# Masked attention readout followed by a ternary-weight quantised feed-forward block

A Trainium2 kernel in raw Bass, and a series of changes to it. Each change is traced through the code, then its result is given.

The kernel runs 32 tiles of 128 rows through a five-stage software pipeline: in step `s` the names `p`, `f`, `m`, `n` and `o` stand for tiles `s` to `s-4`, and 36 steps drain it. Each engine has its own instruction stream, with some steps written out, a `Fori` loop over groups of four, and a written-out tail. Sync loads and stores, the tensor engine does matmuls and transposes into five PSUM tensors, and the scalar, vector and gpsimd engines share norms, softmax, activations and rounding; `weights1` and `weights2` round the two weight matrices before steps 1 and 3. Buffers are fixed SBUF tensors, many with two or four slots chosen by tile number. Nearly every order between instructions, many within one engine included, comes from hand-written semaphores, most of which count tiles.

## The inputs

The reference program's inputs, by name, type and shape:

~~~text
x: float32 [32, 128, 512]
ctx_2048: float32 [32, 128, 512]
mask_BxS2_bk0: bool [32, 128]
L0_ffn_w1: float32 [2048, 512]
L0_ffn_b1: float32 [2048]
L0_ffn_ln_g: float32 [2048]
L0_ffn_ln_b: float32 [2048]
L0_ffn_w2: float32 [512, 2048]
L0_ffn_b2: float32 [512]
~~~

## The kernel

This version passes the check below.

~~~python
from contextlib import ExitStack
import numpy as np
import concourse.bass as bass
from concourse import mybir
ALU = mybir.AluOpType
ACT = mybir.ActivationFunctionType
F32 = mybir.dt.float32
BF16 = mybir.dt.bfloat16
F16 = mybir.dt.float16
U8 = mybir.dt.uint8
AX_X = mybir.AxisListType.X
P = 128
UNROLL = 4
STAGES = 5
EPS = 1e-5
CLIP = 1e-5
QMAX = 127.0
MASKED = 1e30
FLOOR = 1e28
HALF_OFFSET = 1536.0
ROUND = 1.5 * 2.0 ** 23
MAGIC = ROUND + float(0x6600)
PARTS = 6
class Tile:
    def __init__(self, turn, place):
        self.turn, self.place, self.fixed = turn, place, isinstance(turn, int)
    def number(self):
        return self.turn * UNROLL + self.place
    def slot(self, ring):
        return self.place % ring
    def done(self, n=1, m=None):
        return self.turn * (UNROLL * n) + (self.place * n + (n if m is None else m))
    def before(self, back, n=1):
        return self.turn * (UNROLL * n) + (self.place + 1 - back) * n
    def has(self, back):
        if self.fixed:
            return self.number() >= back
        assert self.place >= back - 1
        return True
    def landed(self, ring):
        return self.turn * (16 * UNROLL // ring) + 16 * (self.place // ring + 1)
    def landed_before(self, ring):
        return self.turn * (16 * UNROLL // ring) + 16 * (self.place // ring)
def build(nc, x_in, ctx_in, ctxT_in, mask_in, w1T_in, b1_in, g_in, b_in, w2T_in, b2_in, pick_in, out):
    NT, _, D = x_in.shape
    FF = w1T_in.shape[1]
    DC = D // P
    FC = FF // P
    HALF = FF // 2
    CH = 512
    SCALE = float(D) ** -0.5
    WN = D * FF
    WCOLS = WN // P
    WCH = 2048
    NWC = WCOLS // WCH
    assert NT % UNROLL == 0 and NT >= 2 * UNROLL and D == CH and FF == 4 * CH
    with ExitStack() as stack:
        def sb(name, shape, dt=F32):
            return stack.enter_context(nc.sbuf_tensor(name, shape, dt))
        def sem(name):
            return stack.enter_context(nc.semaphore(name))
        w1q = sb("w1q", [P, DC, FF], BF16)
        w2q = sb("w2q", [P, FC, D], BF16)
        w2raw = sb("w2raw", [P, WCOLS])
        gain = sb("gain", [P, FF])
        b2bc = sb("b2bc", [P, D])
        b1rows = sb("b1rows", [PARTS, FF], BF16)
        gbrows = sb("gbrows", [2 * PARTS, FF], BF16)
        pick = sb("pick", [2 * PARTS, 3])
        rawb = sb("rawb", [PARTS, FF])
        rawg = sb("rawg", [2 * PARTS, FF])
        ident = sb("ident", [P, P])
        ident_b = sb("ident_b", [P, P], BF16)
        ident_h = sb("ident_h", [P, P], F16)
        ones = sb("ones", [P, P])
        ones_b = sb("ones_b", [1, P], BF16)
        c_magic = sb("c_magic", [P, 1])
        c_less = sb("c_less", [P, 1])
        c_round = sb("c_round", [P, 1])
        c_neghalf = sb("c_neghalf", [P, 1])
        c_half = sb("c_half", [P, 1])
        wsum = sb("wsum", [P, 2, NWC])
        wtot = sb("wtot", [P, 2])
        wmean = sb("wmean", [P, 2])
        wscale = sb("wscale", [P, 2])
        w_half = sb("w_half", [P, 1])
        w_back = sb("w_back", [P, 1])
        w_out = sb("w_out", [P, 1])
        x = sb("x", [P, 4, D])
        ctx = sb("ctx", [P, 2, D])
        ctxT = sb("ctxT", [P, 2, DC, P])
        mask = sb("mask", [1, 2, P], U8)
        maskb = sb("maskb", [1, 2, P], BF16)
        xn = sb("xn", [P, 2, D])
        xnT = sb("xnT", [P, D])
        th = sb("th", [P, P])
        den = sb("den", [P, P])
        rden = sb("rden", [P, P])
        prob = sb("prob", [P, P])
        probT = sb("probT", [P, P])
        x1 = sb("x1", [P, 2, D])
        xc = sb("xc", [P, 2, D])
        x1b = sb("x1b", [P, 4, D])
        q1T = sb("q1T", [P, D], BF16)
        work = sb("work", [P, 4, FF])
        w1raw = work[:, :, :].rearrange("p a f -> p (a f)")
        hid = work[:, 0:2, :]
        yb = work[:, 2:4, :]
        q2T = sb("q2T", [P, FF], BF16)
        junk = sb("junk", [P, FF], BF16)
        outb = sb("outb", [P, 2, D])
        st1 = sb("st1", [P, 6])
        mv1 = sb("mv1", [P, 2])
        pv1 = sb("pv1", [P, 1])
        nm1 = sb("nm1", [P, 1])
        rs1 = sb("rs1", [P, 1])
        nmax = sb("nmax", [P, 1])
        nbias = sb("nbias", [P, 1])
        psum_p = sb("psum_p", [P, 1])
        psafe = sb("psafe", [P, 1])
        rsum = sb("rsum", [P, 1])
        st2 = sb("st2", [P, 6])
        mv2 = sb("mv2", [P, 2])
        nm2 = sb("nm2", [P, 1])
        pv2 = sb("pv2", [P, 1])
        rho = sb("rho", [P, 1])
        am1 = sb("am1", [P, 1])
        c1 = sb("c1", [P, 1])
        rc1 = sb("rc1", [P, 1])
        kq1 = sb("kq1", [P, 1])
        hinv = sb("hinv", [P, 2])
        back = sb("back", [P, 1])
        back_r = sb("back_r", [P, 1])
        bcols = sb("bcols", [P, PARTS], BF16)
        brows = sb("brows", [PARTS, P], BF16)
        gsum = sb("gsum", [P, 2])
        mstd = sb("mstd", [P, 2, 1])
        mstd_r = sb("mstd_r", [P, 2, 1])
        gcols = sb("gcols", [P, 2, PARTS], BF16)
        grows = sb("grows", [2 * PARTS, P], BF16)
        vsum = sb("vsum", [P, 1])
        ve = sb("ve", [P, 1])
        eve = sb("eve", [P, 2])
        ysum = sb("ysum", [P, 1])
        pk = sb("pk", [P, 1])
        kap = sb("kap", [P, 1])
        am2 = sb("am2", [P, 1])
        c2 = sb("c2", [P, 1])
        rc2 = sb("rc2", [P, 1])
        kq2 = sb("kq2", [P, 1])
        inv2 = sb("inv2", [P, 2])
        r0 = stack.enter_context(nc.psum_tensor("r0", [P, HALF], F32))
        r1 = stack.enter_context(nc.psum_tensor("r1", [P, HALF], F32))
        r2 = stack.enter_context(nc.psum_tensor("r2", [P, HALF], F32))
        ba = stack.enter_context(nc.psum_tensor("ba", [P, CH], F32))
        bb = stack.enter_context(nc.psum_tensor("bb", [P, CH], F32))
        z_ps = [r1, r0]
        c_ps = [r2, r1]
        t_ps = r2[:, :].bitcast(F16)
        acc = r0[:, 0:CH]
        xnT_ps = ba[:, :]
        probT_ps = ba[:, 0:P]
        q1T_ps = ba[:, 0:D // 2].bitcast(F16)
        brows_ps = ba[0:PARTS, 384:384 + P // 2].bitcast(BF16)
        score_ps = bb[:, 0:P]
        read_ps = bb[:, :]
        grows_ps = bb[0:2 * PARTS, 384:384 + P // 2].bitcast(BF16)
        tot_ps = ba[:, 0:2]
        s_w1 = sem("w1_landed"); s_w2 = sem("w2_landed"); s_gain = sem("gain_landed")
        s_b2 = sem("b2_landed"); s_rows = sem("rows_landed")
        s_const = sem("constants_set"); s_ident = sem("identities_set")
        s_wsum1 = sem("w1_sums"); s_wsum2 = sem("w2_sums")
        s_wtot = sem("weight_totals"); s_wall = sem("weight_sums_all"); s_wsc = sem("weight_scales")
        s_wmean = sem("weight_means"); s_wfac = sem("weight_factors")
        s_wr1 = sem("w1_rounded"); s_wc1 = sem("w1_clamped"); s_w1q = sem("w1_ready")
        s_wr2 = sem("w2_rounded"); s_wc2 = sem("w2_clamped"); s_w2q = sem("w2_ready")
        s_split = sem("row_split_steps")
        s_past = sem("waits_past")
        s_x = [sem(f"x_landed{i}") for i in range(4)]
        s_ctx = [sem(f"ctx_landed{i}") for i in range(2)]
        s_ctxT = [sem(f"ctxT_landed{i}") for i in range(2)]
        s_mask = [sem(f"mask_landed{i}") for i in range(2)]
        s_out = [sem(f"out_stored{i}") for i in range(2)]
        s_st1 = sem("x_stats"); s_mv1 = sem("x_mean_var"); s_pv1 = sem("x_var_eps")
        s_rs1 = sem("x_rstd"); s_xn = sem("xn_ready"); s_maskb = sem("mask_bias_ready")
        s_xnTp = sem("xn_transposed"); s_xnT = sem("xnT_ready"); s_score = sem("scores_ready")
        s_nmax = sem("row_max"); s_nb = sem("softmax_bias"); s_th = sem("softmax_tanh")
        s_den = sem("softmax_den"); s_rden = sem("softmax_rden"); s_prob = sem("probs_ready")
        s_psafe = sem("prob_sum_safe"); s_rsum = sem("prob_sum_inverse")
        s_pTp = sem("probs_transposed"); s_pT = sem("probT_ready"); s_read = sem("readout_ready")
        s_x1 = sem("x1_ready"); s_st2 = sem("x1_stats"); s_mv2 = sem("x1_mean_var")
        s_pv2 = sem("x1_var_eps"); s_rho = sem("rho_ready"); s_xc = sem("x1_centred")
        s_x1b = sem("x1_plus_b2"); s_am1 = sem("x1_absmax"); s_c1 = sem("q1_clip")
        s_rc1 = sem("q1_inverse"); s_kq1 = sem("q1_scale"); s_back = sem("b1_factor"); s_hinv = sem("z_scale")
        s_bsp = sem("b1_factor_parts"); s_q1 = sem("q1_ready")
        s_q1Tp = sem("q1_transposed"); s_q1T = sem("q1T_ready"); s_brow = sem("b1_rows_ready")
        s_z = sem("z_ready"); s_tz = sem("z_tanh"); s_silu = sem("silu_ready")
        s_gelu = sem("gelu_ready"); s_gm = sem("gelu_mean"); s_gv = sem("gelu_var_sum")
        s_gg = sem("gelu_gain"); s_ve = sem("gelu_var_eps"); s_std = sem("gelu_std")
        s_gsp = sem("norm_factor_parts"); s_eve = sem("gelu_eps_var_eps")
        s_growp = sem("norm_rows_transposed"); s_grow = sem("norm_rows_ready")
        s_c = sem("norm_offsets_ready"); s_y = sem("y_ready"); s_am2 = sem("y_absmax")
        s_ysq = sem("y_square_sum"); s_pk = sem("y_power"); s_kap = sem("kappa_ready")
        s_c2 = sem("q2_clip"); s_rc2 = sem("q2_inverse"); s_kq2 = sem("q2_scale"); s_q2 = sem("q2_ready")
        s_inv2 = sem("out_scale")
        s_q2Tp = sem("q2_transposed"); s_q2T = sem("q2T_ready"); s_acc = sem("acc_ready")
        s_o = sem("out_ready")
        SPLIT_STEPS = 16
        block = stack.enter_context(nc.Block())
        def settled(eng):
            eng.sem_inc(s_past, 1)
        def steps(eng, step, weights1=None, weights2=None):
            def tiles(turn, place):
                return [Tile(turn, place - k) for k in range(STAGES)]
            def peeled(s):
                return [t if 0 <= t.place < NT else None for t in tiles(0, s)]
            for s in range(UNROLL):
                if s == 1 and weights1 is not None:
                    weights1()
                if s == 3 and weights2 is not None:
                    weights2()
                step(*peeled(s))
            with eng.Fori(0, NT // UNROLL - 1) as turn:
                for u in range(UNROLL):
                    step(*tiles(turn, UNROLL + u))
            for s in range(NT, NT + STAGES - 1):
                step(*peeled(s))
        @block.sync
        def _(sp):
            def load_x(t):
                if t.has(4):
                    sp.wait_ge(s_x1, t.before(4))
                settled(sp)
                sp.dma_start(x[:, t.slot(4), :], x_in[t.number(), :, :]).then_inc(s_x[t.slot(4)], 16)
            def load_ctx(t):
                if t.has(2):
                    sp.wait_ge(s_score, t.before(2))
                settled(sp)
                sp.dma_start(ctxT[:, t.slot(2), :, :], ctxT_in[t.number(), :, :, :]).then_inc(s_ctxT[t.slot(2)], 16)
                if t.has(2):
                    sp.wait_ge(s_maskb, t.before(2))
                settled(sp)
                sp.dma_start(mask[:, t.slot(2), :], mask_in[t.number(), :, :]).then_inc(s_mask[t.slot(2)], 16)
                if t.has(2):
                    sp.wait_ge(s_read, t.before(2))
                settled(sp)
                sp.dma_start(ctx[:, t.slot(2), :], ctx_in[t.number(), :, :]).then_inc(s_ctx[t.slot(2)], 16)
            load_x(Tile(0, 0))
            load_x(Tile(0, 1))
            load_ctx(Tile(0, 0))
            sp.dma_start(work[:, :, :], w1T_in.rearrange("(c p) f -> p c f", p=P)).then_inc(s_w1, 16)
            for dst, src in ((rawb[:, :], b1_in.to_broadcast((PARTS, FF))), (rawg[0:PARTS, :], g_in.to_broadcast((PARTS, FF))),
                             (rawg[PARTS:2 * PARTS, :], b_in.to_broadcast((PARTS, FF))), (pick[:, :], pick_in)):
                sp.dma_start(dst, src).then_inc(s_rows, 16)
            sp.dma_start(b2bc[:, :], b2_in.to_broadcast((P, D))).then_inc(s_b2, 16)
            sp.dma_start(gain[:, :], g_in.to_broadcast((P, FF))).then_inc(s_gain, 16)
            sp.dma_start(w2raw[:, :].rearrange("p (c d) -> p c d", c=FC),
                         w2T_in.rearrange("(c p) d -> p c d", p=P)).then_inc(s_w2, 16)
            def store(t):
                sp.wait_ge(s_o, t.done())
                settled(sp)
                sp.dma_start(out[t.number(), :, :], outb[:, t.slot(2), :]).then_inc(s_out[t.slot(2)], 16)
            def step(p, f, m, n, o):
                if p is not None:
                    if not (p.fixed and p.place == 0):
                        load_ctx(p)
                    if not (p.fixed and p.place + 2 >= NT):
                        load_x(Tile(p.turn, p.place + 2))
                if o is not None:
                    store(o)
            def tiles(turn, place):
                return [Tile(turn, place - k) for k in range(STAGES)]
            for s in range(UNROLL):
                step(*[t if t.place >= 0 else None for t in tiles(0, s)])
            with sp.Fori(0, NT // UNROLL - 2) as turn:
                for u in range(UNROLL):
                    step(*tiles(turn, UNROLL + u))
            for s in range(NT - UNROLL, NT + STAGES - 1):
                step(*[t if 0 <= t.place < NT else None for t in tiles(0, s)])
            for i in range(2):
                sp.wait_ge(s_out[i], 16 * (NT // 2))
        @block.tensor
        def _(pe):
            def weight_total(k):
                pe.wait_ge(s_const, 1)
                pe.wait_ge(s_wtot, k + 1)
                if k:
                    pe.wait_ge(s_pT, 2)
                pe.matmul(tot_ps[:, k:k + 1], ones[:, :], wtot[:, k:k + 1], start=True, stop=True).then_inc(s_wall, 1)
            def step(p, f, m, n, o):
                if f is not None:
                    if f.fixed and f.place == 0:
                        pe.wait_ge(s_ident, 3)
                    pe.wait_ge(s_xn, f.done())
                    pe.wait_ge(s_pT, f.before(1))
                    if f.fixed and f.place in (0, 2):
                        pe.wait_ge(s_wsc, f.place // 2 + 1)
                    for c in range(DC):
                        mm = pe.transpose(xnT_ps[:, c * P:(c + 1) * P], xn[:, f.slot(2), c * P:(c + 1) * P], ident[:, :])
                    mm.then_inc(s_xnTp, 1)
                if o is not None:
                    pe.wait_ge(s_q2, o.done(2))
                    pe.wait_ge(s_y, o.done(2, 1))
                    q2 = yb[:, o.slot(2), :].bitcast(F16).rearrange("p (n h) -> p n h", h=2)
                    for c in range(FC):
                        mm = pe.transpose(t_ps[:, c * P:(c + 1) * P], q2[:, c * P:(c + 1) * P, 0], ident_h[:, :])
                        if c == FC // 2 - 1 or c == FC - 1:
                            mm.then_inc(s_q2Tp, 1)
                if n is not None:
                    pe.wait_ge(s_gsp, n.done(4))
                    pe.wait_ge(s_x1, n.done() if n.fixed and n.place + 1 == NT else n.done() + 1)
                    pe.transpose(grows_ps, gcols[:, :, :].rearrange("p a b -> p (a b)"), ident_b[:, :]).then_inc(s_growp, 1)
                def second(o, c0, c1):
                    for c in range(c0, c1):
                        mm = pe.matmul(acc, q2T[:, c * P:(c + 1) * P], w2q[:, c, :], start=(c == 0), stop=(c == FC - 1))
                    return mm
                if o is not None:
                    pe.wait_ge(s_q2T, o.done(2, 1))
                    if o.fixed or o.place == 0:
                        pe.wait_ge(s_w2q, NWC)
                    pe.wait_ge(s_silu, SILU_BEFORE(o))
                    second(o, 0, FC // 2)
                if n is not None:
                    pe.wait_ge(s_grow, n.done())
                    for h in range(2):
                        if h == 0:
                            if n.has(1):
                                pe.wait_ge(s_q2T, n.before(1, 2))
                        else:
                            pe.wait_ge(s_silu, SILU_FIRST(n))
                        for c in range(2):
                            f0 = h * HALF + c * CH
                            mm = pe.matmul(c_ps[h][:, c * CH:(c + 1) * CH], grows[:, :], gbrows[:, f0:f0 + CH],
                                           start=True, stop=True)
                        mm.then_inc(s_c, 1)
                if f is not None:
                    pe.wait_ge(s_ctxT[f.slot(2)], f.landed(2))
                    pe.wait_ge(s_maskb, f.done())
                    pe.wait_ge(s_xnT, f.done())
                    pe.wait_ge(s_x1, f.before(1))
                    if n is not None:
                        pe.wait_ge(s_grow, n.done())
                    pe.matmul(score_ps, ones_b[:, :], maskb[:, f.slot(2), :], start=True, stop=False)
                    for c in range(DC):
                        mm = pe.matmul(score_ps, xnT[:, c * P:(c + 1) * P], ctxT[:, f.slot(2), c, :],
                                       start=False, stop=(c == DC - 1))
                    mm.then_inc(s_score, 1)
                if o is not None:
                    pe.wait_ge(s_q2T, o.done(2))
                    second(o, FC // 2, FC).then_inc(s_acc, 1)
                if m is not None:
                    pe.wait_ge(s_q1, m.done())
                    pe.wait_ge(s_bsp, m.done(4))
                    if f is not None:
                        pe.wait_ge(s_xnT, f.done())
                    else:
                        pe.wait_ge(s_pT, m.done())
                    q1 = xc[:, m.slot(2), :].bitcast(F16).rearrange("p (n h) -> p n h", h=2)
                    for c in range(DC):
                        pe.transpose(q1T_ps[:, c * P:(c + 1) * P], q1[:, c * P:(c + 1) * P, 0], ident_h[:, :])
                    pe.transpose(brows_ps, bcols[:, :], ident_b[:, :]).then_inc(s_q1Tp, 1)
                def first(m, h):
                    for c in range(2):
                        f0 = h * HALF + c * CH
                        pe.matmul(z_ps[h][:, c * CH:(c + 1) * CH], brows[:, :], b1rows[:, f0:f0 + CH],
                                  start=True, stop=False)
                    for k in range(DC):
                        for c in range(2):
                            f0 = h * HALF + c * CH
                            mm = pe.matmul(z_ps[h][:, c * CH:(c + 1) * CH], q1T[:, k * P:(k + 1) * P],
                                           w1q[:, k, f0:f0 + CH], start=False, stop=(k == DC - 1))
                    mm.then_inc(s_z, 1)
                if m is not None:
                    if m.fixed and m.place == 0:
                        pe.wait_ge(s_w1q, NWC)
                        pe.wait_ge(s_split, SPLIT_STEPS)
                    pe.wait_ge(s_q1T, m.done())
                    pe.wait_ge(s_brow, m.done())
                    if n is not None:
                        pe.wait_ge(s_y, n.done(2))
                    first(m, 0)
                if f is not None:
                    pe.wait_ge(s_prob, f.done())
                    if m is not None:
                        pe.wait_ge(s_brow, m.done())
                        pe.wait_ge(s_q1T, m.done())
                    pe.transpose(probT_ps, prob[:, :], ident[:, :]).then_inc(s_pTp, 1)
                if m is not None:
                    if o is not None:
                        pe.wait_ge(s_o, o.done())
                    else:
                        pe.wait_ge(s_silu, m.before(1, 2))
                    first(m, 1)
                if f is not None:
                    pe.wait_ge(s_ctx[f.slot(2)], f.landed(2))
                    pe.wait_ge(s_pT, f.done())
                    pe.wait_ge(s_nmax, f.done())
                    pe.wait_ge(s_th, f.done())
                    pe.matmul(read_ps, probT[:, :], ctx[:, f.slot(2), :], start=True, stop=True).then_inc(s_read, 1)
            def SILU_BEFORE(o):
                return min(o.done(2) + 2, 2 * NT) if o.fixed else o.done(2) + 2
            def SILU_FIRST(n):
                return n.done(2, 1)
            steps(pe, step, lambda: weight_total(0), lambda: weight_total(1))
        @block.scalar
        def _(act):
            def to_bf16(raw, dst, clamped, ready):
                flat = dst[:, :, :].rearrange("p a b -> p (a b)")
                for c in range(NWC):
                    act.wait_ge(clamped, c + 1)
                    act.activation(flat[:, c * WCH:(c + 1) * WCH], raw[:, c * WCH:(c + 1) * WCH], ACT.Identity,
                                   bias=c_round[:, 0:1]).then_inc(ready, 1)
            def weights1():
                to_bf16(w1raw, w1q, s_wc1, s_w1q)
            def weights2():
                act.wait_ge(s_w2, 16)
                act.wait_ge(s_gv, 1)
                for c in range(NWC):
                    act.wait_ge(s_wsum2, c)
                    act.activation(junk[:, :], w2raw[:, c * WCH:(c + 1) * WCH], ACT.Abs,
                                   accum_out=wsum[:, 1, c:c + 1]).then_inc(s_wsum2, 1)
                to_bf16(w2raw, w2q, s_wc2, s_w2q)
            act.wait_ge(s_const, 1)
            def step(p, f, m, n, o):
                if f is not None:
                    act.wait_ge(s_xnTp, f.done())
                    act.wait_ge(s_score, f.before(1))
                    act.activation(xnT[:, :], xnT_ps, ACT.Copy).then_inc(s_xnT, 1)
                if n is not None:
                    act.wait_ge(s_growp, n.done())
                    act.wait_ge(s_c, n.before(1, 2))
                    act.activation(grows[:, :], grows_ps, ACT.Copy).then_inc(s_grow, 1)
                if f is not None:
                    act.wait_ge(s_score, f.done())
                    act.wait_ge(s_nb, f.done())
                    act.wait_ge(s_prob, f.before(1))
                    act.activation(th[:, :], score_ps, ACT.Tanh, bias=nbias[:, 0:1], scale=SCALE / 2).then_inc(s_th, 1)
                if n is not None:
                    act.wait_ge(s_y, n.done(2))
                    act.wait_ge(s_pk, n.before(1))
                    if n.fixed and n.place == 0:
                        act.wait_ge(s_wsum2, NWC)
                    act.activation(junk[:, :], yb[:, n.slot(2), :], ACT.Square, accum_out=ysum[:, 0:1]).then_inc(s_ysq, 1)
                if m is not None:
                    act.wait_ge(s_q1Tp, m.done())
                    act.wait_ge(s_z, m.before(1, 2))
                    act.activation(q1T[:, :], q1T_ps, ACT.Identity, bias=c_less[:, 0:1]).then_inc(s_q1T, 1)
                    act.activation(brows[:, :], brows_ps, ACT.Copy).then_inc(s_brow, 1)
                def tanh_z(m, h):
                    act.wait_ge(s_z, m.done(2, 1 + h))
                    act.wait_ge(s_hinv, m.done())
                    if h == 0 and m.has(2):
                        act.wait_ge(s_gg, m.before(2, 2))
                        act.wait_ge(s_gv, m.before(2))
                    act.activation(hid[:, m.slot(2), h * HALF:(h + 1) * HALF], z_ps[h][:, :], ACT.Tanh,
                                   scale=hinv[:, m.slot(2):m.slot(2) + 1]).then_inc(s_tz, 1)
                if m is not None:
                    tanh_z(m, 0)
                if f is not None:
                    act.wait_ge(s_pTp, f.done())
                    act.wait_ge(s_read, f.before(1))
                    act.activation(probT[:, :], probT_ps, ACT.Copy).then_inc(s_pT, 1)
                if m is not None:
                    tanh_z(m, 1)
                    for h in range(2):
                        hh = hid[:, m.slot(2), h * HALF:(h + 1) * HALF]
                        act.wait_ge(s_silu, m.done(2, 1 + h))
                        act.wait_ge(s_gm, m.before(1))
                        act.activation(hh, hh, ACT.Gelu, scale=hinv[:, m.slot(2):m.slot(2) + 1],
                                       accum_out=gsum[:, h:h + 1]).then_inc(s_gelu, 1)
                if f is not None:
                    act.wait_ge(s_xc, f.done())
                    act.wait_ge(s_am1, f.done())
                    act.wait_ge(s_kq1, f.done())
                    act.activation(xc[:, f.slot(2), :], xc[:, f.slot(2), :], ACT.Identity, bias=c_magic[:, 0:1],
                                   scale=kq1[:, 0:1]).then_inc(s_q1, 1)
                if m is not None:
                    act.wait_ge(s_gm, m.done())
                    act.wait_ge(s_ve, m.before(1))
                    if n is not None:
                        act.wait_ge(s_ysq, n.done())
                    act.activation(junk[:, :], hid[:, m.slot(2), :], ACT.Square, bias=mstd[:, 0, 0:1],
                                   accum_out=vsum[:, 0:1]).then_inc(s_gv, 1)
            steps(act, step, weights1, weights2)
        @block.gpsimd
        def _(pool):
            pool.memset(ident[:, :], 0.0).then_inc(s_ident, 1)
            pool.wait_ge(s_ident, 1)
            pool.affine_select(out=ident[:, :], in_=ident[:, :], compare_op=ALU.not_equal, fill=1.0, base=0,
                               pattern=[[-1, P]], channel_multiplier=1).then_inc(s_ident, 1)
            for k, (tile, value) in enumerate(((c_magic, MAGIC), (c_less, -HALF_OFFSET), (c_round, -ROUND), (c_neghalf, -0.5),
                                (c_half, 0.5), (ones, 1.0))):
                mm = pool.memset(tile[:, :], value)
            pool.memset(ones_b[:, :], 1.0).then_inc(s_const, 1)
            def round_weights(raw, k, ready):
                pool.wait_ge(s_wsc, k + 1)
                for c in range(NWC):
                    ww = raw[:, c * WCH:(c + 1) * WCH]
                    pool.tensor_scalar(ww, ww, wscale[:, k:k + 1], ROUND, ALU.mult, ALU.add).then_inc(ready, 1)
            def weights1():
                round_weights(w1raw, 0, s_wr1)
                pool.wait_ge(s_gain, 16)
                pool.wait_ge(s_b2, 16)
            def weights2():
                round_weights(w2raw, 1, s_wr2)
            def step(p, f, m, n, o):
                if p is not None:
                    pool.wait_ge(s_mv1, p.done())
                    pool.wait_ge(s_xn, p.before(1))
                    settled(pool)
                    pool.tensor_scalar(pv1[:, :], mv1[:, 1:2], 1.0, EPS, ALU.mult, ALU.add).then_inc(s_pv1, 1)
                    pool.tensor_scalar(nm1[:, :], mv1[:, 0:1], -1.0, 0.0, ALU.mult, ALU.add).then_inc(s_pv1, 1)
                    pool.wait_ge(s_pv1, p.done(2))
                    pool.tensor_tensor(rs1[:, :], pv1[:, :], c_neghalf[:, :], ALU.pow).then_inc(s_rs1, 1)
                    pool.wait_ge(s_rs1, p.done())
                    if p.has(2):
                        pool.wait_ge(s_xnTp, p.before(2))
                    settled(pool)
                    pool.tensor_scalar(xn[:, p.slot(2), :], x[:, p.slot(4), :], nm1[:, 0:1], rs1[:, 0:1],
                                       ALU.add, ALU.mult).then_inc(s_xn, 1)
                    pool.wait_ge(s_mask[p.slot(2)], p.landed(2))
                    if p.has(2):
                        pool.wait_ge(s_score, p.before(2))
                    settled(pool)
                    pool.tensor_scalar(maskb[:, p.slot(2), :], mask[:, p.slot(2), :], MASKED, -MASKED,
                                       ALU.mult, ALU.add).then_inc(s_maskb, 1)
                if n is not None:
                    pool.wait_ge(s_ysq, n.done())
                    pool.wait_ge(s_eve, n.done())
                    pool.wait_ge(s_kap, n.before(1))
                    settled(pool)
                    pool.tensor_scalar(pk[:, :], ysum[:, :], 1.0 / FF, eve[:, n.slot(2):n.slot(2) + 1],
                                       ALU.mult, ALU.add).then_inc(s_pk, 1)
                    pool.wait_ge(s_pk, n.done())
                    pool.wait_ge(s_kq2, n.before(1))
                    pool.tensor_tensor(kap[:, :], pk[:, :], c_neghalf[:, :], ALU.pow).then_inc(s_kap, 1)
                if f is not None:
                    pool.wait_ge(s_mv2, f.done())
                    settled(pool)
                    pool.tensor_scalar(nm2[:, :], mv2[:, 0:1], -1.0, 0.0, ALU.mult, ALU.add).then_inc(s_pv2, 1)
                    pool.tensor_scalar(pv2[:, :], mv2[:, 1:2], 1.0 + EPS, EPS * EPS, ALU.mult, ALU.add).then_inc(s_pv2, 1)
                    pool.wait_ge(s_pv2, f.done(2))
                    pool.wait_ge(s_q1Tp, f.before(2)) if f.has(2) else None
                    settled(pool)
                    pool.tensor_scalar(xc[:, f.slot(2), :], x1[:, f.slot(2), :], nm2[:, 0:1], 1.0,
                                       ALU.add, ALU.mult).then_inc(s_xc, 1)
                    pool.wait_ge(s_kq1, f.before(1))
                    pool.tensor_tensor(rho[:, :], pv2[:, :], c_neghalf[:, :], ALU.pow).then_inc(s_rho, 1)
                if n is not None:
                    pool.wait_ge(s_kq2, n.done())
                    pool.wait_ge(s_am2, n.done())
                    for h in range(2):
                        yy = yb[:, n.slot(2), h * HALF:(h + 1) * HALF]
                        settled(pool)
                        pool.tensor_scalar(yy, yy, kq2[:, 0:1], MAGIC, ALU.mult, ALU.add).then_inc(s_q2, 1)
                if f is not None:
                    if f.has(4):
                        pool.wait_ge(s_o, f.before(4))
                    pool.tensor_tensor(x1b[:, f.slot(4), :], x1[:, f.slot(2), :], b2bc[:, :], ALU.add).then_inc(s_x1b, 1)
                if m is not None:
                    for h in range(2):
                        pool.wait_ge(s_gelu, m.done(2, 1 + h))
                        if h == 0:
                            if m.has(2):
                                pool.wait_ge(s_q2Tp, m.before(2, 2))
                        pool.tensor_tensor(yb[:, m.slot(2), h * HALF:(h + 1) * HALF],
                                           hid[:, m.slot(2), h * HALF:(h + 1) * HALF],
                                           gain[:, h * HALF:(h + 1) * HALF], ALU.mult).then_inc(s_gg, 1)
                    pool.wait_ge(s_ve, m.done())
                    pool.wait_ge(s_gsp, m.before(1, 4))
                    pool.tensor_tensor(mstd[:, 1, :], ve[:, :], c_half[:, :], ALU.pow).then_inc(s_std, 1)
            steps(pool, step, weights1, weights2)
        @block.vector
        def _(dve):
            dve.wait_ge(s_ident, 2)
            dve.tensor_copy(ident_b[:, :], ident[:, :])
            dve.tensor_copy(ident_h[:, :], ident[:, :]).then_inc(s_ident, 1)
            def scale_of(k):
                dve.wait_ge(s_wall, k + 1)
                dve.tensor_scalar(wmean[:, k:k + 1], tot_ps[:, k:k + 1], 1.0 / WN, CLIP, ALU.mult, ALU.max).then_inc(s_wmean, 1)
                dve.wait_ge(s_wmean, k + 1)
                if k == 0:
                    dve.tensor_scalar(w_half[:, :], wmean[:, 0:1], 0.5 / QMAX, None, ALU.mult).then_inc(s_wfac, 1)
                else:
                    dve.tensor_scalar(w_out[:, :], wmean[:, 1:2], 1.0 / QMAX, None, ALU.mult).then_inc(s_wfac, 1)
                dve.reciprocal(wscale[:, k:k + 1], wmean[:, k:k + 1]).then_inc(s_wsc, 1)
            def clamp(raw, rounded, clamped):
                for c in range(NWC):
                    dve.wait_ge(rounded, c + 1)
                    ww = raw[:, c * WCH:(c + 1) * WCH]
                    dve.tensor_scalar(ww, ww, ROUND - 1.0, ROUND + 1.0, ALU.max, ALU.min).then_inc(clamped, 1)
            def split_rows():
                dve.wait_ge(s_rows, 64)
                done = 0
                def then(ins):
                    nonlocal done
                    done += 1
                    ins.then_inc(s_split, 1)
                    dve.wait_ge(s_split, done)
                for raw, rows, K in ((rawb[:, :], b1rows[:, :], PARTS), (rawg[:, :], gbrows[:, :], 2 * PARTS)):
                    part = q2T[0:K, :]
                    then(dve.tensor_copy(part, raw))
                    then(dve.tensor_scalar(rows, part, pick[0:K, 0:1], None, ALU.mult))
                    then(dve.tensor_tensor(raw, raw, part, ALU.subtract))
                    then(dve.tensor_copy(part, raw))
                    then(dve.scalar_tensor_tensor(out=rows, in0=part, scalar=pick[0:K, 1:2], in1=rows,
                                                  op0=ALU.mult, op1=ALU.add))
                    then(dve.tensor_tensor(raw, raw, part, ALU.subtract))
                    then(dve.tensor_copy(part, raw))
                    then(dve.scalar_tensor_tensor(out=rows, in0=part, scalar=pick[0:K, 2:3], in1=rows,
                                                  op0=ALU.mult, op1=ALU.add))
                assert done == SPLIT_STEPS
            def weights1():
                dve.wait_ge(s_w1, 16)
                for c in range(NWC):
                    dve.tensor_reduce(wsum[:, 0, c:c + 1], w1raw[:, c * WCH:(c + 1) * WCH], AX_X, ALU.add,
                                      apply_absolute_value=True).then_inc(s_wsum1, 1)
                dve.wait_ge(s_wsum1, NWC)
                dve.tensor_reduce(wtot[:, 0:1], wsum[:, 0, :], AX_X, ALU.add).then_inc(s_wtot, 1)
                scale_of(0)
                dve.wait_ge(s_wsc, 1)
                dve.tensor_scalar(w_back[:, :], wscale[:, 0:1], QMAX, None, ALU.mult).then_inc(s_wfac, 1)
                split_rows()
                clamp(w1raw, s_wr1, s_wc1)
            def weights2():
                dve.wait_ge(s_wsum2, NWC)
                dve.tensor_reduce(wtot[:, 1:2], wsum[:, 1, :], AX_X, ALU.add).then_inc(s_wtot, 1)
                scale_of(1)
                clamp(w2raw, s_wr2, s_wc2)
            def parts(v, rest, cols, done, at, first):
                q = len(v.shape) == 3
                pre = (slice(None), slice(None)) if q else (slice(None),)
                wide = lambda a, n: a.to_broadcast((P, 2, n) if q else (P, n))
                dve.tensor_copy(cols[pre + (slice(0, 3),)], wide(v, 3)).then_inc(done, 1)
                dve.wait_ge(done, at(1))
                dve.tensor_tensor(rest, v, cols[pre + (slice(0, 1),)], ALU.subtract).then_inc(done, 1)
                dve.wait_ge(done, at(2))
                dve.tensor_copy(cols[pre + (slice(3, 5),)], wide(rest, 2)).then_inc(done, 1)
                dve.wait_ge(done, at(3))
                dve.tensor_tensor(cols[pre + (slice(5, 6),)], rest, cols[pre + (slice(3, 4),)], ALU.subtract).then_inc(done, 1)
            def step(p, f, m, n, o):
                if o is not None:
                    dve.wait_ge(s_acc, o.before(1))
                    for h in range(2):
                        dve.wait_ge(s_q2Tp, o.done(2, 1 + h))
                        dve.tensor_scalar(q2T[:, h * HALF:(h + 1) * HALF], t_ps[:, h * HALF:(h + 1) * HALF],
                                          -HALF_OFFSET, None, ALU.add).then_inc(s_q2T, 1)
                if p is not None:
                    dve.wait_ge(s_x[p.slot(4)], p.landed(4))
                    dve.bn_stats(st1[:, :], x[:, p.slot(4), :]).then_inc(s_st1, 1)
                    dve.wait_ge(s_st1, p.done())
                    dve.wait_ge(s_pv1, p.before(1, 2))
                    settled(dve)
                    dve.bn_aggr(mv1[:, :], st1[:, :]).then_inc(s_mv1, 1)
                if n is not None:
                    dve.wait_ge(s_std, n.done())
                    dve.wait_ge(s_growp, n.before(1))
                    parts(mstd[:, :, :], mstd_r[:, :, :], gcols[:, :, :], s_gsp, lambda k: n.done(4, k), 0)
                    for h in range(2):
                        dve.wait_ge(s_gg, n.done(2, 1 + h))
                        dve.wait_ge(s_c, n.done(2, 1 + h))
                        yy = yb[:, n.slot(2), h * HALF:(h + 1) * HALF]
                        dve.tensor_tensor(yy, yy, c_ps[h][:, :], ALU.add).then_inc(s_y, 1)
                if f is not None:
                    dve.wait_ge(s_score, f.done())
                    dve.tensor_reduce(nmax[:, :], score_ps, AX_X, ALU.max, negate=True).then_inc(s_nmax, 1)
                    dve.wait_ge(s_nmax, f.done())
                    dve.wait_ge(s_th, f.before(1))
                    dve.tensor_scalar(nbias[:, :], nmax[:, :], FLOOR, SCALE / 2, ALU.min, ALU.mult).then_inc(s_nb, 1)
                if n is not None:
                    dve.wait_ge(s_y, n.done(2))
                    dve.tensor_reduce(am2[:, :], yb[:, n.slot(2), :], AX_X, ALU.max,
                                      apply_absolute_value=True).then_inc(s_am2, 1)
                if f is not None:
                    dve.wait_ge(s_th, f.done())
                    dve.tensor_scalar(den[:, :], th[:, :], -1.0, 1.0, ALU.mult, ALU.add).then_inc(s_den, 1)
                    dve.wait_ge(s_den, f.done())
                    dve.reciprocal(rden[:, :], den[:, :]).then_inc(s_rden, 1)
                    dve.wait_ge(s_rden, f.done())
                    dve.wait_ge(s_pTp, f.before(1))
                    dve.scalar_tensor_tensor(out=prob[:, :], in0=th[:, :], scalar=1.0, in1=rden[:, :], op0=ALU.add,
                                             op1=ALU.mult, accum_out=psum_p[:, 0:1]).then_inc(s_prob, 1)
                    dve.wait_ge(s_prob, f.done())
                    dve.tensor_scalar(psafe[:, :], psum_p[:, :], 0.5, None, ALU.max).then_inc(s_psafe, 1)
                    dve.wait_ge(s_psafe, f.done())
                    dve.reciprocal(rsum[:, :], psafe[:, :]).then_inc(s_rsum, 1)
                if o is not None:
                    dve.wait_ge(s_acc, o.done())
                    dve.wait_ge(s_x1b, o.done())
                    dve.wait_ge(s_inv2, o.done())
                    dve.wait_ge(s_out[o.slot(2)], o.landed_before(2))
                    dve.scalar_tensor_tensor(out=outb[:, o.slot(2), :], in0=acc, scalar=inv2[:, o.slot(2):o.slot(2) + 1],
                                             in1=x1b[:, o.slot(4), :], op0=ALU.mult, op1=ALU.add).then_inc(s_o, 1)
                if m is not None:
                    for h in range(2):
                        dve.wait_ge(s_tz, m.done(2, 1 + h))
                        hh = hid[:, m.slot(2), h * HALF:(h + 1) * HALF]
                        dve.scalar_tensor_tensor(out=hh, in0=hh, scalar=1.0, in1=z_ps[h][:, :], op0=ALU.add,
                                                 op1=ALU.mult).then_inc(s_silu, 1)
                if n is not None:
                    dve.wait_ge(s_am2, n.done())
                    dve.wait_ge(s_kap, n.done())
                    dve.tensor_scalar(c2[:, :], am2[:, :], kap[:, 0:1], CLIP, ALU.mult, ALU.max).then_inc(s_c2, 1)
                    dve.wait_ge(s_c2, n.done())
                    dve.reciprocal(rc2[:, :], c2[:, :]).then_inc(s_rc2, 1)
                    dve.wait_ge(s_rc2, n.done())
                    dve.wait_ge(s_q2, n.before(1, 2))
                    dve.tensor_scalar(kq2[:, :], rc2[:, :], kap[:, 0:1], QMAX, ALU.mult, ALU.mult).then_inc(s_kq2, 1)
                    dve.wait_ge(s_wfac, 3)
                    dve.tensor_scalar(inv2[:, n.slot(2):n.slot(2) + 1], c2[:, :], w_out[:, 0:1], None,
                                      ALU.mult).then_inc(s_inv2, 1)
                if f is not None:
                    dve.wait_ge(s_read, f.done())
                    dve.wait_ge(s_rsum, f.done())
                    if f.has(2):
                        dve.wait_ge(s_x1b, f.before(2))
                    dve.scalar_tensor_tensor(out=x1[:, f.slot(2), :], in0=read_ps, scalar=rsum[:, 0:1],
                                             in1=x[:, f.slot(4), :], op0=ALU.mult, op1=ALU.add).then_inc(s_x1, 1)
                    dve.wait_ge(s_x1, f.done())
                    dve.bn_stats(st2[:, :], x1[:, f.slot(2), :]).then_inc(s_st2, 1)
                    dve.wait_ge(s_st2, f.done())
                    dve.wait_ge(s_pv2, f.before(1, 2))
                    settled(dve)
                    dve.bn_aggr(mv2[:, :], st2[:, :]).then_inc(s_mv2, 1)
                if m is not None:
                    dve.wait_ge(s_gelu, m.done(2))
                    dve.wait_ge(s_gv, m.before(1))
                    dve.tensor_scalar(mstd[:, 0, :], gsum[:, 0:1], gsum[:, 1:2], -1.0 / FF, ALU.add, ALU.mult).then_inc(s_gm, 1)
                if f is not None:
                    dve.wait_ge(s_xc, f.done())
                    dve.tensor_reduce(am1[:, :], xc[:, f.slot(2), :], AX_X, ALU.max,
                                      apply_absolute_value=True).then_inc(s_am1, 1)
                    dve.wait_ge(s_am1, f.done())
                    dve.wait_ge(s_rho, f.done())
                    dve.tensor_scalar(c1[:, :], am1[:, :], rho[:, 0:1], CLIP, ALU.mult, ALU.max).then_inc(s_c1, 1)
                    dve.wait_ge(s_c1, f.done())
                    dve.reciprocal(rc1[:, :], c1[:, :]).then_inc(s_rc1, 1)
                    dve.wait_ge(s_rc1, f.done())
                    dve.wait_ge(s_q1, f.before(1))
                    dve.tensor_scalar(kq1[:, :], rc1[:, :], rho[:, 0:1], QMAX, ALU.mult, ALU.mult).then_inc(s_kq1, 1)
                    if f.has(2):
                        dve.wait_ge(s_gelu, f.before(2, 2))
                    dve.tensor_scalar(hinv[:, f.slot(2):f.slot(2) + 1], c1[:, :], w_half[:, 0:1], None,
                                      ALU.mult).then_inc(s_hinv, 1)
                    dve.tensor_scalar(back[:, :], rc1[:, :], w_back[:, 0:1], None, ALU.mult).then_inc(s_back, 1)
                    dve.wait_ge(s_back, f.done())
                    dve.wait_ge(s_q1Tp, f.before(1))
                    parts(back[:, :], back_r[:, :], bcols[:, :], s_bsp, lambda k: f.done(4, k), 0)
                if m is not None:
                    dve.wait_ge(s_gv, m.done())
                    dve.wait_ge(s_std, m.before(1))
                    dve.tensor_scalar(ve[:, :], vsum[:, :], 1.0 / FF, EPS, ALU.mult, ALU.add).then_inc(s_ve, 1)
                    dve.wait_ge(s_ve, m.done())
                    dve.tensor_scalar(eve[:, m.slot(2):m.slot(2) + 1], ve[:, :], EPS, None, ALU.mult).then_inc(s_eve, 1)
            steps(dve, step, weights1, weights2)
_OUT = ((32, 128, 512), "float32")
def kernel(**inputs):
    import concourse.bacc as _bacc
    from concourse.bass_utils import run_bass_kernel_spmd as _run
    nc = _bacc.Bacc("TRN2", target_bir_lowering=False, num_devices=1)
    ctx = np.asarray(inputs["ctx_2048"])
    B, M, D = ctx.shape
    FF = np.asarray(inputs["L0_ffn_w1"]).shape[0]
    pick = np.zeros((2 * PARTS, 3), np.float32)
    for r in range(2 * PARTS):
        pick[r, (0, 1, 2, 0, 1, 0)[r % PARTS]] = 1.0
    laid = {
        "x": inputs["x"],
        "ctx": ctx,
        "ctxT": ctx.reshape(B, M, D // P, P).transpose(0, 3, 2, 1),
        "mask": np.asarray(inputs["mask_BxS2_bk0"]).reshape(B, 1, M),
        "w1T": np.asarray(inputs["L0_ffn_w1"]).T,
        "b1": np.asarray(inputs["L0_ffn_b1"]).reshape(1, FF),
        "g": np.asarray(inputs["L0_ffn_ln_g"]).reshape(1, FF),
        "b": np.asarray(inputs["L0_ffn_ln_b"]).reshape(1, FF),
        "w2T": np.asarray(inputs["L0_ffn_w2"]).T,
        "b2": np.asarray(inputs["L0_ffn_b2"]).reshape(1, D),
        "pick": pick,
    }
    arrays, args = {}, []
    for name, a in laid.items():
        a = np.ascontiguousarray(a)
        arrays[f"in_{name}_dram"] = a
        args.append(nc.dram_tensor(f"in_{name}_dram", a.shape, mybir.dt.from_np(a.dtype), kind="ExternalInput").ap())
    args.append(nc.dram_tensor("out_0_dram", _OUT[0], F32, kind="ExternalOutput").ap())
    build(nc, *args)
    r = _run(nc, [arrays], core_ids=[0])
    return r.results[0]["out_0_dram"]
~~~

## The check

Each version is built for the chip and then run in the instruction-level simulator with its race detector on. The run must end, and the outputs must be finite and agree with the reference within bounds. A version can fail by a data race (a PSUM bank conflict among them), a semaphore race, a deadlock, NaN or inf, wrong values, a read of memory that it has not written, or a refusal by the build. The simulator fills memory that was never written with NaN and refuses most reads of bytes that still belong to an earlier tile.

## Change 1, to the kernel above

~~~diff
--- before.py
+++ after.py
@@ -175,7 +175,6 @@
         s_wr1 = sem("w1_rounded"); s_wc1 = sem("w1_clamped"); s_w1q = sem("w1_ready")
         s_wr2 = sem("w2_rounded"); s_wc2 = sem("w2_clamped"); s_w2q = sem("w2_ready")
         s_split = sem("row_split_steps")
-        s_past = sem("waits_past")
         s_x = [sem(f"x_landed{i}") for i in range(4)]
         s_ctx = [sem(f"ctx_landed{i}") for i in range(2)]
         s_ctxT = [sem(f"ctxT_landed{i}") for i in range(2)]
@@ -208,7 +207,7 @@
         SPLIT_STEPS = 16
         block = stack.enter_context(nc.Block())
         def settled(eng):
-            eng.sem_inc(s_past, 1)
+            eng.wait_ge(s_const, 1)
         def steps(eng, step, weights1=None, weights2=None):
             def tiles(turn, place):
                 return [Tile(turn, place - k) for k in range(STAGES)]
@@ -438,8 +437,6 @@
                 if n is not None:
                     act.wait_ge(s_y, n.done(2))
                     act.wait_ge(s_pk, n.before(1))
-                    if n.fixed and n.place == 0:
-                        act.wait_ge(s_wsum2, NWC)
                     act.activation(junk[:, :], yb[:, n.slot(2), :], ACT.Square, accum_out=ysum[:, 0:1]).then_inc(s_ysq, 1)
                 if m is not None:
                     act.wait_ge(s_q1Tp, m.done())
@@ -477,8 +474,6 @@
                 if m is not None:
                     act.wait_ge(s_gm, m.done())
                     act.wait_ge(s_ve, m.before(1))
-                    if n is not None:
-                        act.wait_ge(s_ysq, n.done())
                     act.activation(junk[:, :], hid[:, m.slot(2), :], ACT.Square, bias=mstd[:, 0, 0:1],
                                    accum_out=vsum[:, 0:1]).then_inc(s_gv, 1)
             steps(act, step, weights1, weights2)
@@ -768,7 +763,7 @@
         "x": inputs["x"],
         "ctx": ctx,
         "ctxT": ctx.reshape(B, M, D // P, P).transpose(0, 3, 2, 1),
-        "mask": np.asarray(inputs["mask_BxS2_bk0"]).reshape(B, 1, M),
+        "mask": np.asarray(inputs["mask_BxS2_bk0"]).view(np.uint8).reshape(B, 1, M),
         "w1T": np.asarray(inputs["L0_ffn_w1"]).T,
         "b1": np.asarray(inputs["L0_ffn_b1"]).reshape(1, FF),
         "g": np.asarray(inputs["L0_ffn_ln_g"]).reshape(1, FF),
~~~

The change drops `s_past`, makes `settled` a wait on `s_const`, removes the scalar engine's `s_wsum2` and `s_ysq` waits before its two `Square` activations, and passes the mask as a uint8 view. Two things are to be checked: whether successive writes of `junk` remain ordered by the waits that are left, and whether `s_const` reaches 1 without depending on any engine that waits in `settled`.

Only the scalar engine writes `junk`: the `Square` of `yb`, the `Square` of `hid`, and four `Abs`. In a step the `hid` write waits `s_gm`, which the vector engine raises behind `dve.wait_ge(s_kap, n.done())`; gpsimd raises `s_kap` behind `s_pk`, and that behind `pool.wait_ge(s_ysq, n.done())`. The next step's `yb` write waits `s_y`, which lies behind `s_std`, `s_ve` and `dve.wait_ge(s_gv, m.done())`. The `Abs` keep their `s_gv` and `s_wsum2` waits, and `to_bf16` then waits `s_wc2`, raised behind `dve.wait_ge(s_wsum2, NWC)`. These queues are strict FIFO (the Trainium skill, "PSUM — Partial Sum Buffer"), so each consecutive pair stays ordered.

`s_const` gets its one increment from gpsimd's memset of `ones_b`. The only wait ahead of it is `pool.wait_ge(s_ident, 1)`, met by gpsimd's first memset. Gpsimd calls `settled` only later, in `step`, so the sync and vector waits close no circle. No line waits on `s_past`, and a view that still reshapes to `(B, 1, M)` carries the same bytes.

Verdict: it passes the check.

Result: the version passed the check.

## Change 2, to the kernel above

~~~diff
--- before.py
+++ after.py
@@ -12,6 +12,7 @@
 P = 128
 UNROLL = 4
 STAGES = 5
+PEELED = 6
 EPS = 1e-5
 CLIP = 1e-5
 QMAX = 127.0
@@ -35,7 +36,7 @@
     def has(self, back):
         if self.fixed:
             return self.number() >= back
-        assert self.place >= back - 1
+        assert self.place >= back
         return True
     def landed(self, ring):
         return self.turn * (16 * UNROLL // ring) + 16 * (self.place // ring + 1)
@@ -214,16 +215,17 @@
                 return [Tile(turn, place - k) for k in range(STAGES)]
             def peeled(s):
                 return [t if 0 <= t.place < NT else None for t in tiles(0, s)]
-            for s in range(UNROLL):
+            for s in range(PEELED):
                 if s == 1 and weights1 is not None:
                     weights1()
                 if s == 3 and weights2 is not None:
                     weights2()
                 step(*peeled(s))
-            with eng.Fori(0, NT // UNROLL - 1) as turn:
+            turns = (NT - PEELED) // UNROLL
+            with eng.Fori(0, turns) as turn:
                 for u in range(UNROLL):
-                    step(*tiles(turn, UNROLL + u))
-            for s in range(NT, NT + STAGES - 1):
+                    step(*tiles(turn, PEELED + u))
+            for s in range(PEELED + turns * UNROLL, NT + STAGES - 1):
                 step(*peeled(s))
         @block.sync
         def _(sp):
@@ -268,15 +270,7 @@
                         load_x(Tile(p.turn, p.place + 2))
                 if o is not None:
                     store(o)
-            def tiles(turn, place):
-                return [Tile(turn, place - k) for k in range(STAGES)]
-            for s in range(UNROLL):
-                step(*[t if t.place >= 0 else None for t in tiles(0, s)])
-            with sp.Fori(0, NT // UNROLL - 2) as turn:
-                for u in range(UNROLL):
-                    step(*tiles(turn, UNROLL + u))
-            for s in range(NT - UNROLL, NT + STAGES - 1):
-                step(*[t if 0 <= t.place < NT else None for t in tiles(0, s)])
+            steps(sp, step)
             for i in range(2):
                 sp.wait_ge(s_out[i], 16 * (NT // 2))
         @block.tensor
@@ -316,7 +310,7 @@
                     return mm
                 if o is not None:
                     pe.wait_ge(s_q2T, o.done(2, 1))
-                    if o.fixed or o.place == 0:
+                    if o.fixed and o.place == 0:
                         pe.wait_ge(s_w2q, NWC)
                     pe.wait_ge(s_silu, SILU_BEFORE(o))
                     second(o, 0, FC // 2)
@@ -477,8 +471,6 @@
                 if m is not None:
                     act.wait_ge(s_gm, m.done())
                     act.wait_ge(s_ve, m.before(1))
-                    if n is not None:
-                        act.wait_ge(s_ysq, n.done())
                     act.activation(junk[:, :], hid[:, m.slot(2), :], ACT.Square, bias=mstd[:, 0, 0:1],
                                    accum_out=vsum[:, 0:1]).then_inc(s_gv, 1)
             steps(act, step, weights1, weights2)
@@ -768,7 +760,7 @@
         "x": inputs["x"],
         "ctx": ctx,
         "ctxT": ctx.reshape(B, M, D // P, P).transpose(0, 3, 2, 1),
-        "mask": np.asarray(inputs["mask_BxS2_bk0"]).reshape(B, 1, M),
+        "mask": np.asarray(inputs["mask_BxS2_bk0"]).view(np.uint8).reshape(B, 1, M),
         "w1T": np.asarray(inputs["L0_ffn_w1"]).T,
         "b1": np.asarray(inputs["L0_ffn_b1"]).reshape(1, FF),
         "g": np.asarray(inputs["L0_ffn_ln_g"]).reshape(1, FF),
~~~

The change peels `PEELED` steps before the loop, runs sync through `steps`, tightens the assertion in `has`, narrows the `s_w2q` wait, drops the `s_ysq` wait, and views the mask as uint8. Two things are to be checked: whether sync's looped `load_x` calls stay below tile `NT`, and whether the two `Square` writes of `junk` in a step are ordered by the remaining waits.

`turns` is (32 - 6) // 4 = 6, so the loop runs 24 steps, 6 to 29, after the six peeled ones; the tail runs 30 to 35. Sync's looped `p` ends at 29, and `load_x(Tile(p.turn, p.place + 2))` therefore ends at tile 31. In the tail `p` is fixed, and `p.place + 2 >= NT` skips 32 and 33. Every load stays inside `x_in`. The looped `f`, `m` and `n` start at places 5, 4 and 3, above each `back` they pass to `has`. Tile 0 is `o` in peeled step 4, so `o.fixed and o.place == 0` still catches its `s_w2q` wait.

The `Square` of `yb` raises `s_ysq` for `n`. Gpsimd waits for that before `pk`, and for `s_pk` before `kap`. The vector engine passes `dve.wait_ge(s_kap, n.done())` before, in the same step, it writes `mstd[:, 0, :]` and raises `s_gm` for `m`. The `Square` of `hid` waits `act.wait_ge(s_gm, m.done())`, so the earlier write of `junk` has completed.

Verdict: it passes the check.

Result: the version passed the check.

## Change 3, on top of change 2

~~~diff
--- before.py
+++ after.py
@@ -432,8 +432,6 @@
                 if n is not None:
                     act.wait_ge(s_y, n.done(2))
                     act.wait_ge(s_pk, n.before(1))
-                    if n.fixed and n.place == 0:
-                        act.wait_ge(s_wsum2, NWC)
                     act.activation(junk[:, :], yb[:, n.slot(2), :], ACT.Square, accum_out=ysum[:, 0:1]).then_inc(s_ysq, 1)
                 if m is not None:
                     act.wait_ge(s_q1Tp, m.done())
@@ -471,6 +469,8 @@
                 if m is not None:
                     act.wait_ge(s_gm, m.done())
                     act.wait_ge(s_ve, m.before(1))
+                    if n is not None:
+                        act.wait_ge(s_ysq, n.done())
                     act.activation(junk[:, :], hid[:, m.slot(2), :], ACT.Square, bias=mstd[:, 0, 0:1],
                                    accum_out=vsum[:, 0:1]).then_inc(s_gv, 1)
             steps(act, step, weights1, weights2)
@@ -760,7 +760,7 @@
         "x": inputs["x"],
         "ctx": ctx,
         "ctxT": ctx.reshape(B, M, D // P, P).transpose(0, 3, 2, 1),
-        "mask": np.asarray(inputs["mask_BxS2_bk0"]).view(np.uint8).reshape(B, 1, M),
+        "mask": np.asarray(inputs["mask_BxS2_bk0"]).reshape(B, 1, M),
         "w1T": np.asarray(inputs["L0_ffn_w1"]).T,
         "b1": np.asarray(inputs["L0_ffn_b1"]).reshape(1, FF),
         "g": np.asarray(inputs["L0_ffn_ln_g"]).reshape(1, FF),
~~~

The change removes the scalar engine's `s_wsum2` wait before the first `Square` of `yb`, restores its `s_ysq` wait before the `Square` of `hid`, and passes the mask without the uint8 view. Two things are to be checked: whether the `Abs` writes of `junk` in `weights2` are ordered before that first `Square`, and whether the mask's DRAM dtype suits a plain DMA into the `U8` buffer `mask`.

`weights2` stands ahead of step 3, whose `n` is tile 0, the first `Square` of `yb`. On the scalar engine the four `Abs` raise `s_wsum2` to 4, and `to_bf16` follows with `act.wait_ge(clamped, c + 1)` on `s_wc2`. The vector engine raises `s_wc2` in `clamp`, which its own `weights2` reaches only behind `dve.wait_ge(s_wsum2, NWC)`, with `NWC` 4. Passing the first `s_wc2` wait therefore already means that all four `Abs` have completed, and the `Square` comes later on the same queue. The restored `s_ysq` wait counts a `Square` issued earlier in its own step, so it blocks nothing that it needs.

The array viewed as uint8 reshaped to `(B, 1, M)`, so each element is one byte. Without the view the entry is word for word the printed kernel's own, loaded into the same `U8` buffer from sync. The Trainium skill, "DMA: Bandwidth & Descriptors", reserves casts for gpsimd; here one-byte elements are copied unchanged, and `maskb` gets the same values.

Verdict: it passes the check.

Result: the version passed the check.

## Change 4, on top of change 1

~~~diff
--- before.py
+++ after.py
@@ -175,6 +175,7 @@
         s_wr1 = sem("w1_rounded"); s_wc1 = sem("w1_clamped"); s_w1q = sem("w1_ready")
         s_wr2 = sem("w2_rounded"); s_wc2 = sem("w2_clamped"); s_w2q = sem("w2_ready")
         s_split = sem("row_split_steps")
+        s_past = sem("waits_past")
         s_x = [sem(f"x_landed{i}") for i in range(4)]
         s_ctx = [sem(f"ctx_landed{i}") for i in range(2)]
         s_ctxT = [sem(f"ctxT_landed{i}") for i in range(2)]
@@ -207,7 +208,7 @@
         SPLIT_STEPS = 16
         block = stack.enter_context(nc.Block())
         def settled(eng):
-            eng.wait_ge(s_const, 1)
+            eng.sem_inc(s_past, 1)
         def steps(eng, step, weights1=None, weights2=None):
             def tiles(turn, place):
                 return [Tile(turn, place - k) for k in range(STAGES)]
@@ -413,9 +414,7 @@
                 to_bf16(w1raw, w1q, s_wc1, s_w1q)
             def weights2():
                 act.wait_ge(s_w2, 16)
-                act.wait_ge(s_gv, 1)
                 for c in range(NWC):
-                    act.wait_ge(s_wsum2, c)
                     act.activation(junk[:, :], w2raw[:, c * WCH:(c + 1) * WCH], ACT.Abs,
                                    accum_out=wsum[:, 1, c:c + 1]).then_inc(s_wsum2, 1)
                 to_bf16(w2raw, w2q, s_wc2, s_w2q)
~~~

The change restores `s_past` and the `sem_inc` in `settled`, and removes from the scalar engine's `weights2` the wait on `s_gv` and the per-chunk wait on `s_wsum2`. Two things are to be checked: whether the `Abs` writes of `junk` are ordered after the earlier `Square` and after one another, and whether increments of `s_past` from several engines leave every waited value unaffected.

Step 2 on the scalar engine ends with the `Square` of `hid` for tile 0, which writes `junk` and raises `s_gv`. `weights2` comes next, and its first `Abs` writes all of `junk` behind `act.wait_ge(s_w2, 16)` alone. `s_w2` counts a load that sync issued in its prologue, so it says nothing about the `Square`. The newest scalar completion that any passed wait proves is the second `Gelu` of tile 0, through `s_gelu` and then `s_gm`. The Trainium skill, "ScalarE: Activation LUTs", states that back-to-back ACTIVATEs overlap, so issue order does not stand in for the missing wait. The first `Abs` races with the `Square` over `junk`.

The four `Abs` also lack any semaphore order among themselves, but the first of them meets the `Square` earlier in program order. `s_past` appears only in its definition and in `settled`; no line waits on it, so its increments change no waited count.

Nothing reads `junk`, and the accumulated sums go to separate columns, so no output depends on the bytes of `junk`; the check's rule on unordered writes is broken.

Verdict: it fails with a data race.

Result: the version failed with a data race.

~~~text
RaceCondition: Single-core race (core 0)
WRITE(junk) without proper synchronization with prior op WRITE(junk) which is Activation instruction #19, but this WRITE is only synchronized with Activation instructions through #17.
Prior Instruction I-1274 : ACT Activation wait:S[gelu_var_eps]>=0 out=[dt.bfloat16@junk_set:[[2048, 128], [1, 2048]], dt.float32@vsum_set:[[1, 128], [1, 1]]] in=[dt.float32@work_set:[[8192, 128], [1, 2048]], dt.float32@mstd_set:[[2, 128], [1, 1]], 1, 0] func=ActivationFunctionType.Square  update:S[gelu_var_sum]++1
Current Instruction I-1276 : ACT Activation wait:S[w2_landed]>=16 out=[dt.bfloat16@junk_set:[[2048, 128], [1, 2048]], dt.float32@wsum_set+4:[[8, 128], [1, 1]]] in=[dt.float32@w2raw_set:[[8192, 128], [1, 2048]], 0, 1, 0] func=ActivationFunctionType.Abs  update:S[w2_sums]++1
~~~

## Change 5, on top of change 3

~~~diff
--- before.py
+++ after.py
@@ -270,7 +270,15 @@
                         load_x(Tile(p.turn, p.place + 2))
                 if o is not None:
                     store(o)
-            steps(sp, step)
+            def tiles(turn, place):
+                return [Tile(turn, place - k) for k in range(STAGES)]
+            for s in range(UNROLL):
+                step(*[t if t.place >= 0 else None for t in tiles(0, s)])
+            with sp.Fori(0, NT // UNROLL - 2) as turn:
+                for u in range(UNROLL):
+                    step(*tiles(turn, UNROLL + u))
+            for s in range(NT - UNROLL, NT + STAGES - 1):
+                step(*[t if 0 <= t.place < NT else None for t in tiles(0, s)])
             for i in range(2):
                 sp.wait_ge(s_out[i], 16 * (NT // 2))
         @block.tensor
@@ -432,6 +440,8 @@
                 if n is not None:
                     act.wait_ge(s_y, n.done(2))
                     act.wait_ge(s_pk, n.before(1))
+                    if n.fixed and n.place == 0:
+                        act.wait_ge(s_wsum2, NWC)
                     act.activation(junk[:, :], yb[:, n.slot(2), :], ACT.Square, accum_out=ysum[:, 0:1]).then_inc(s_ysq, 1)
                 if m is not None:
                     act.wait_ge(s_q1Tp, m.done())
~~~

The change gives sync its own loop again, peeling `UNROLL` steps while the other engines peel `PEELED`, and restores the scalar engine's `s_wsum2` wait before the first `Square` of `yb`. Two things are to be checked: whether sync's three ranges load and store every tile exactly once, and whether every looped tile on which sync calls `has` satisfies `self.place >= back`.

Sync's peeled steps are 0 to 3, its loop runs `NT // UNROLL - 2` = 6 turns for steps 4 to 27, and its tail runs 28 to 35. `load_x` takes tiles 0 and 1 in the prologue, then `p.place + 2` for `p` from 0 to 29, which is 2 to 31; `p` 30 and 31 are fixed and skip it. `load_ctx` takes tile 0 in the prologue and 1 to 31 in the steps. `store` takes `o` from step 4 to step 35, tiles 0 to 31. Each happens once. The counts in `done`, `before` and `landed` depend on tile numbers, so the other engines may peel six steps.

In sync's loop `p` has place 4 or more. `load_ctx` asks `has(2)`, and `load_x` asks `has(4)` of place 6 or more; `store` asks nothing. The assertion holds for all of them.

The restored `act.wait_ge(s_wsum2, NWC)` asks for 4, and the four `Abs` that raise it stand earlier on the scalar queue, in `weights2`.

Verdict: it passes the check.

Result: the version passed the check.

## Change 6, on top of change 1

~~~diff
--- before.py
+++ after.py
@@ -12,6 +12,7 @@
 P = 128
 UNROLL = 4
 STAGES = 5
+PEELED = 6
 EPS = 1e-5
 CLIP = 1e-5
 QMAX = 127.0
@@ -213,16 +214,17 @@
                 return [Tile(turn, place - k) for k in range(STAGES)]
             def peeled(s):
                 return [t if 0 <= t.place < NT else None for t in tiles(0, s)]
-            for s in range(UNROLL):
+            for s in range(PEELED):
                 if s == 1 and weights1 is not None:
                     weights1()
                 if s == 3 and weights2 is not None:
                     weights2()
                 step(*peeled(s))
-            with eng.Fori(0, NT // UNROLL - 1) as turn:
+            turns = (NT - PEELED) // UNROLL
+            with eng.Fori(0, turns) as turn:
                 for u in range(UNROLL):
-                    step(*tiles(turn, UNROLL + u))
-            for s in range(NT, NT + STAGES - 1):
+                    step(*tiles(turn, PEELED + u))
+            for s in range(PEELED + turns * UNROLL, NT + STAGES - 1):
                 step(*peeled(s))
         @block.sync
         def _(sp):
@@ -413,9 +415,7 @@
                 to_bf16(w1raw, w1q, s_wc1, s_w1q)
             def weights2():
                 act.wait_ge(s_w2, 16)
-                act.wait_ge(s_gv, 1)
                 for c in range(NWC):
-                    act.wait_ge(s_wsum2, c)
                     act.activation(junk[:, :], w2raw[:, c * WCH:(c + 1) * WCH], ACT.Abs,
                                    accum_out=wsum[:, 1, c:c + 1]).then_inc(s_wsum2, 1)
                 to_bf16(w2raw, w2q, s_wc2, s_w2q)
~~~

The change peels `PEELED` steps in `steps`, leaves sync's own loop as it was, and removes the `s_gv` and per-chunk `s_wsum2` waits from the scalar engine's `weights2`. Two things are to be checked: whether the peeled, looped and final ranges cover every step exactly once with matching semaphore counts, and whether the `Abs` writes of `junk` are ordered against one another and the preceding `Square`.

The peeled steps are 0 to 5, `turns` is 26 // 4 = 6, the loop covers 6 to 29 and the tail 30 to 35. Sync covers 0 to 3, 4 to 27 and 28 to 35. Both make 36 steps, and the per-tile counts come from tile numbers, so the differing splits agree. `o` is fixed in steps 4 and 5, so the `s_w2q` wait still precedes the first use of `w2q`.

In step 2 the scalar engine issues the `Square` of `hid` for tile 0 into `junk`, raising `s_gv`. `weights2` follows, and its first `Abs` writes `junk` behind `act.wait_ge(s_w2, 16)`, a count that only the load of `w2raw` raises. Up to there the scalar waits prove completion as far as tile 0's second `Gelu`, through `s_gm`, and not the `Square` issued after it. These two writes of `junk` are unordered.

The later `Abs` have no semaphore order among themselves either, but the first pair comes earlier in the program. Nothing reads `junk`, so no output depends on its bytes; the race rule is what breaks.

Verdict: it fails with a data race.

Result: the version failed with a data race.

~~~text
RaceCondition: Single-core race (core 0)
WRITE(junk) without proper synchronization with prior op WRITE(junk) which is Activation instruction #19, but this WRITE is only synchronized with Activation instructions through #17.
Prior Instruction I-1693 : ACT Activation wait:S[gelu_var_eps]>=0 out=[dt.bfloat16@junk_set:[[2048, 128], [1, 2048]], dt.float32@vsum_set:[[1, 128], [1, 1]]] in=[dt.float32@work_set:[[8192, 128], [1, 2048]], dt.float32@mstd_set:[[2, 128], [1, 1]], 1, 0] func=ActivationFunctionType.Square  update:S[gelu_var_sum]++1
Current Instruction I-1695 : ACT Activation wait:S[w2_landed]>=16 out=[dt.bfloat16@junk_set:[[2048, 128], [1, 2048]], dt.float32@wsum_set+4:[[8, 128], [1, 1]]] in=[dt.float32@w2raw_set:[[8192, 128], [1, 2048]], 0, 1, 0] func=ActivationFunctionType.Abs  update:S[w2_sums]++1
~~~
